# A change to a kernel

A Trainium2 kernel in Tile for eight cores. Each change is traced through the code before it is run; then its result is given, and at the end why.

## The inputs

From the reference program:

~~~python
kernel_name = 'mk_pixart_seq_d1_seqx_r4_5fe24f'
~~~

The reference program's inputs, by name, type and shape, before any split over the cores:

~~~text
x: bfloat16 [16, 256, 256]
cond_1024: bfloat16 [16, 256]
ctx_1024: bfloat16 [16, 256, 256]
L0_xcond_W_mod: bfloat16 [256, 1536]
L0_xcond_b_mod: bfloat16 [1536]
L0_xcond_W_qkv: bfloat16 [256, 768]
L0_xcond_b_qkv: bfloat16 [768]
L0_xcond_W_proj: bfloat16 [256, 256]
L0_xcond_b_proj: bfloat16 [256]
L0_xcond_W_qc: bfloat16 [256, 256]
L0_xcond_b_qc: bfloat16 [256]
L0_xcond_W_kvc: bfloat16 [256, 512]
L0_xcond_b_kvc: bfloat16 [512]
L0_xcond_W_cproj: bfloat16 [256, 256]
L0_xcond_b_cproj: bfloat16 [256]
L0_xcond_W_mlp1: bfloat16 [256, 1024]
L0_xcond_b_mlp1: bfloat16 [1024]
L0_xcond_W_mlp2: bfloat16 [1024, 256]
L0_xcond_b_mlp2: bfloat16 [256]
~~~

## The kernel

This version passes the check below.

~~~python
from concourse import bass, mybir
from concourse.libnrt import PhysicalAddress
from concourse.masks import make_identity
from concourse.replica_groups import get_dma_mask_from_physical, logical_to_physical_core_id
ACT = mybir.ActivationFunctionType
ALU = mybir.AluOpType
AX = mybir.AxisListType
BF = mybir.dt.bfloat16
F32 = mybir.dt.float32
I32 = mybir.dt.int32
EPS = 1e-6
SAFE = 65536.0
W8 = ("core_a", "core_b", "hbm")
def input_shard_spec():
    return {
        "x": (W8, None, None),
        "cond_1024": (W8, None),
        "ctx_1024": (W8, None, None),
    }
def kernel(tc, ins, outs):
    nc = tc.nc
    out = outs[0]
    g = lambda n: ins["L0_xcond_" + n]
    with (
        tc.sbuf_pool(name="w", bufs=1) as wp,
        tc.psum_pool(name="ps", bufs=2) as pS,
        tc.psum_pool(name="pv", bufs=1) as pV,
        tc.psum_pool(name="pa", bufs=1) as pA,
        tc.psum_pool(name="pb", bufs=1) as pB,
        tc.psum_pool(name="pn", bufs=1) as pN,
    ):
        sb = lambda shape, dt, name: wp.tile(shape, dt, name=name)
        pC = [pA, pB]
        bank = lambda name, pool: pool.tile([128, 2, 256], F32, name=name, tag="M")
        bankb = lambda name, pool: pool.tile([128, 2, 512], BF, name=name, tag="M")
        big = lambda name: pS.tile([128, 2, 2, 256], F32, name=name, tag="S")
        xt = [sb([128, 2, 256], BF, f"x{b}") for b in range(2)]
        ct = [sb([128, 2, 256], BF, f"c{b}") for b in range(2)]
        rowsC = sb([4, 128], BF, "rowsC")
        rowsM = sb([128, 128], BF, "rowsM")
        sel = sb([128, 12, 2], BF, "sel")
        nc.vector.memset(rowsM[:], 0.0)
        nc.vector.memset(rowsM[32:33, :], 1.0)
        nc.vector.memset(sel[:], 0.0)
        nc.vector.memset(sel[32:33, 2:4, :], 1.0)
        nc.vector.memset(sel[32:33, 8:10, :], 1.0)
        rowsA = sb([6, 128], BF, "rowsA")
        rowsB = sb([6, 128], BF, "rowsB")
        brow = sb([128, 3, 256], BF, "brow")
        bgate = sb([128, 2, 256], BF, "bgate")
        wmod = sb([128, 2, 1536], BF, "wmod")
        wqkv = sb([128, 2, 768], BF, "wqkv")
        wproj = sb([128, 2, 256], BF, "wproj")
        wqc = sb([128, 2, 256], BF, "wqc")
        wkvc = sb([128, 2, 512], BF, "wkvc")
        wcproj = sb([128, 2, 256], BF, "wcproj")
        wm1 = sb([128, 2, 1024], BF, "wm1")
        wm2 = sb([128, 8, 256], BF, "wm2")
        kc = lambda w: w.rearrange("(k p) n -> p k n", p=128)
        tok = lambda t, b: t[b].rearrange("(p j) d -> p j d", j=2)
        vec = lambda v: v.rearrange("(c p) -> c p", p=128)
        row = lambda v, lo: v[lo:lo + 256].unsqueeze(0)
        with tc.block(schedule_with_timeline_sim=True):
            nc.sync.dma_start(out=xt[0][:], in_=tok(ins["x"], 0))
            nc.scalar.dma_start(out=rowsC[:], in_=ins["cond_1024"].rearrange("b (k p) -> (b k) p", p=128))
            nc.scalar.preload_act_table_set("natural_log_exp_and_others")
            dma = nc.sync.dma_start
            dma(out=wmod[:, :, 0:512], in_=kc(g("W_mod"))[:, :, 0:512])
            dma(out=rowsM[0:12, :], in_=vec(g("b_mod")))
            dma(out=wqkv[:], in_=kc(g("W_qkv")))
            dma(out=rowsA[:], in_=vec(g("b_qkv")))
            dma(out=xt[1][:], in_=tok(ins["x"], 1))
            dma(out=wmod[:, :, 512:768], in_=kc(g("W_mod"))[:, :, 512:768])
            dma(out=wproj[:], in_=kc(g("W_proj")))
            dma(out=ct[0][:], in_=tok(ins["ctx_1024"], 0))
            dma(out=wkvc[:], in_=kc(g("W_kvc")))
            dma(out=rowsB[0:2, :], in_=vec(g("b_qc")))
            dma(out=rowsB[2:6, :], in_=vec(g("b_kvc")))
            dma(out=wqc[:], in_=kc(g("W_qc")))
            dma(out=ct[1][:], in_=tok(ins["ctx_1024"], 1))
            dma(out=wcproj[:], in_=kc(g("W_cproj")))
            dma(out=wmod[:, :, 768:1536], in_=kc(g("W_mod"))[:, :, 768:1536])
            dma(out=wm2[:], in_=kc(g("W_mlp2")))
            dma(out=wm1[:], in_=kc(g("W_mlp1")))
            ident = sb([128, 128], BF, "ident")
            make_identity(nc, ident[:])
            nc.gpsimd.tensor_copy(sel[0:12, :, :], ident[0:12, 0:12].unsqueeze(2).to_broadcast([12, 12, 2]))
            bm1 = sb([128, 512], BF, "bm1")
            ones2 = sb([128, 2, 256], BF, "ones2")
            nc.gpsimd.memset(bgate[:], 0.0)
            nc.gpsimd.memset(bm1[:], 0.0)
            nc.gpsimd.tensor_copy(ones2[:], ident[:, 0:2].unsqueeze(2).to_broadcast([128, 2, 256]))
            nc.gpsimd.memset(brow[:], 0.0)
            for i in range(2):
                dma(out=bgate[0:1, i, :], in_=row(g("b_mod"), 512 + 768 * i))
            dma(out=bm1[0:2, :].rearrange("e (i p) -> e i p", p=128), in_=g("b_mlp1").rearrange("(i e p) -> e i p", e=2, p=128))
            for i, nm in enumerate(("b_proj", "b_cproj", "b_mlp2")):
                dma(out=brow[0:1, i, :], in_=row(g(nm), 0))
            ones = sb([128, 128], BF, "ones")
            nc.vector.memset(ones[:], 1.0)
            mhalf = sb([128, 2], F32, "mhalf")
            nc.gpsimd.memset(mhalf[:], -0.5)
            epsb = sb([128, 1], F32, "epsb")
            nc.vector.memset(epsb[:], EPS)
            vaug = {}
            for a in "sc":
                for b in range(2):
                    vaug[a, b] = sb([128, 2, 16, 17], BF, f"vaug{a}{b}")
                    nc.gpsimd.memset(vaug[a, b][:, :, :, 16:17], 1.0)
            blk8b = sb([128, 8], BF, "blk8b")
            blk8 = sb([128, 8], F32, "blk8")
            with nc.allow_low_precision("sums of 0/1 entries"):
                nc.vector.tensor_reduce(blk8b[:], ident[:].rearrange("p (h s) -> p h s", s=16), axis=AX.X, op=ALU.add)
            nc.vector.tensor_copy(blk8[:], blk8b[:])
            prod = sb([128, 4], F32, "prod")
            blkf = sb([128, 128], BF, "blkf")
            nc.vector.tensor_copy(blkf[:].rearrange("p (h s) -> p h s", s=16), blk8b[:].unsqueeze(2).to_broadcast([128, 8, 16]))
            def stats(src, name, on_pool, into=None):
                st = sb([128, 2, 6], F32, name + "st")
                mv, rs = into or (sb([128, 2, 2], F32, name + "mv"), sb([128, 2], F32, name + "rs"))
                for j in range(2):
                    nc.vector.bn_stats(st[:, j, :], src[:, j, :])
                for j in range(2):
                    nc.vector.bn_aggr(mv[:, j, :], st[:, j, :])
                if on_pool:
                    ve = sb([128, 2], F32, name + "ve")
                    nc.vector.tensor_scalar(ve[:], mv[:, :, 1], EPS, None, ALU.add)
                    nc.gpsimd.tensor_tensor(rs[:], ve[:], mhalf[:], ALU.pow)
                else:
                    lv = sb([128, 2], F32, name + "lv")
                    nc.scalar.activation(lv[:], mv[:, :, 1], ACT.Ln, bias=epsb[:])
                    nc.scalar.activation(rs[:], lv[:], ACT.Exp, scale=-0.5)
                return mv, rs
            def norm_T(src, name, xT, on_pool, eng, mod_b=None, on_act_T=False, pool=None, evac_act=False, split=False, known=None):
                mv, rs = known or stats(src, name, on_pool)
                if split:
                    yield
                xn = sb([128, 2, 256], BF, name + "xn")
                for j in range(2):
                    eng.tensor_scalar(xn[:, j, :], src[:, j, :], mv[:, j, 0:1], rs[:, j:j + 1], ALU.subtract, ALU.mult)
                yield
                tp = bankb(name + "tp", pool)
                tpv = tp[:, 0, :].rearrange("p (c t) -> p c t", c=2)
                tp2 = bankb(name + "tq", pN) if on_act_T else None
                for c in range(2):
                    for j in range(2):
                        dst = tp2[:, 0, j * 128:(j + 1) * 128] if on_act_T and c else tpv[:, c, j * 128:(j + 1) * 128]
                        nc.tensor.transpose(dst, xn[:, j, c * 128:(c + 1) * 128], ident[:])
                if mod_b is None:
                    copy(xT[:], tpv, evac_act)
                else:
                    i0, b = mod_b
                    for c in range(2):
                        if on_act_T and c:
                            nc.scalar.activation(xT[:, c, :], tp2[:, 0, 0:256], ACT.Identity, scale=mod[:, i0 + 2 + c, b:b + 1], bias=mod[:, i0 + c, b:b + 1])
                        else:
                            nc.vector.tensor_scalar(xT[:, c, :], tpv[:, c, :], mod[:, i0 + 2 + c, b:b + 1], mod[:, i0 + c, b:b + 1], ALU.mult, ALU.add)
                yield
            def chan_mm(ps, w, lo, xT):
                for k in range(2):
                    nc.tensor.matmul(ps, lhsT=w[:, k, lo:lo + 128], rhs=xT[:, k, :], start=k == 0, stop=k == 1)
            def tok_mm(ps, w, lo, xT, j, nk=2):
                for k in range(nk):
                    nc.tensor.matmul(ps, lhsT=xT[:, k, j * 128:(j + 1) * 128], rhs=w[:, k, lo:lo + 256], start=k == 0, stop=k == nk - 1)
            def tok_mm2(ps, w, xT, bias):
                nk = xT.shape[1]
                nc.tensor.matmul(ps[:], lhsT=ones[:], rhs=bias.unsqueeze(1).to_broadcast([128, 2, 256]), start=True, stop=False)
                for k in range(nk):
                    for j in range(2):
                        mm = nc.tensor.matmul(ps[:, j, :], lhsT=xT[:, k, j * 128:(j + 1) * 128], rhs=w[:, k, :], start=False, stop=k == nk - 1 and j == 1)
                return mm
            def copy(dst, src, on_act):
                if on_act:
                    nc.scalar.copy(dst, src)
                else:
                    nc.vector.tensor_copy(dst, src)
            def make_q(w, lo, xT, bcol, q, n, b):
                ps = [bank(f"{n}qp", pC[b]), bank(f"{n}qq", pC[1 - b])]
                for m in range(2):
                    chan_mm(ps[m][:, 0, :], w, lo + m * 128, xT)
                nc.vector.tensor_scalar(q[:, 0, :], ps[0][:, 0, :], bcol(0), None, ALU.add)
                nc.scalar.activation(q[:, 1, :], ps[1][:, 0, :], ACT.Identity, bias=bcol(1))
                yield
            def make_k(w, lo, xT, k, n, on_act, pool=None):
                ps = bank(f"{n}kp", pool)
                for m in range(2):
                    chan_mm(ps[:, m, :], w, lo + m * 128, xT)
                copy(k[:], ps[:], on_act)
                yield
            def make_v(w, lo, xT, va, n, on_act, pool=None):
                ps = bank(f"{n}vp", pool)
                for j in range(2):
                    tok_mm(ps[:, j, :], w, lo, xT, j)
                copy(va[:, :, :, 0:16], ps[:].rearrange("p j (h d) -> p j h d", d=16), on_act)
                yield
            def head_max(sq, mx, n, pool):
                ps = bank(n + "np", pool)
                for i in range(4):
                    c, tt = i // 2, i % 2
                    nc.tensor.matmul(ps[:, 0, i * 8:i * 8 + 8], lhsT=sq[:, c, tt * 128:(tt + 1) * 128], rhs=blk8b[:], start=True, stop=True)
                nc.vector.tensor_reduce(mx, ps[:, 0, 0:32], axis=AX.X, op=ALU.max)
                yield
            def sq_max(t, mx, n, eng, pool):
                sq = sb([128, 2, 256], BF, n + "sq")
                eng.tensor_tensor(sq[:], t[:], t[:], ALU.mult)
                yield
                yield from head_max(sq, mx, n, pool)
            def guard(n, ai, mx, k, ks, pool):
                ps = bank(n + "pr", pool)
                for i in (1, 0):
                    nc.tensor.matmul(ps[:, 0, i * 128:(i + 1) * 128], lhsT=mx[:, i:i + 1].to_broadcast([128, 128]), rhs=ident[:], start=True, stop=True)
                m2 = sb([128, 2], F32, n + "m2")
                rec = sb([128, 1], F32, n + "rec")
                nc.vector.tensor_reduce(m2[:], ps[:, 0, :].rearrange("p (i k) -> p i k", i=2), axis=AX.X, op=ALU.max)
                nc.vector.tensor_scalar(prod[:, ai:ai + 1], m2[:, 0:1], m2[:, 1:2], SAFE, ALU.mult, ALU.max)
                nc.vector.reciprocal(rec[:], prod[:, ai:ai + 1])
                last["ks", ai] = nc.vector.tensor_scalar(ks[:], k[:], rec[:], SAFE, ALU.mult, ALU.mult)
                yield
            last = {}
            def mask_q(qm, q, how):
                for h in range(8):
                    o = qm[:, :, h, :]
                    if how[h] == "d":
                        r = slice(16 * h, 16 * h + 16)
                        nc.sync.dma_start(out=qm[r, :, h, :], in_=q[r, :, :])
                    elif how[h] == "a":
                        nc.scalar.activation(o, q[:], ACT.Copy, scale=blk8[:, h:h + 1])
                    else:
                        eng = nc.vector if how[h] == "v" else nc.gpsimd
                        eng.tensor_scalar(o, q[:], blk8[:, h:h + 1], None, ALU.mult)
                yield
            def q_bound():
                ps = bank("gram", pN)
                for c in range(2):
                    sl_ = slice(c * 128, (c + 1) * 128)
                    for k in range(2):
                        nc.tensor.matmul(ps[:, c, 0:128], lhsT=wqc[:, k, sl_], rhs=wqc[:, k, sl_], start=k == 0, stop=k == 1)
                ab = sb([128, 2, 128], BF, "gabs")
                nc.scalar.activation(ab[:], ps[:, :, 0:128], ACT.Abs)
                bsq = sb([128, 2], BF, "bsq")
                nc.vector.tensor_tensor(bsq[:], colsB[:, 0:2], colsB[:, 0:2], ALU.mult)
                yield
                pr = bank("gsum", pN)
                for c in range(2):
                    nc.tensor.matmul(pr[:, 0, c * 8:c * 8 + 8], lhsT=ab[:, c, :], rhs=blk8b[:], start=True, stop=True)
                nc.tensor.matmul(pr[:, 1, 0:2], lhsT=blkf[:], rhs=bsq[:], start=True, stop=True)
                sel = sb([128, 2, 8], F32, "gsel")
                rsum = sb([128, 2], F32, "grs")
                nc.vector.tensor_tensor(sel[:], pr[:, 0, 0:16].rearrange("p (c h) -> p c h", c=2), blk8[:].unsqueeze(1).to_broadcast([128, 2, 8]), ALU.mult)
                nc.vector.tensor_reduce(rsum[:], sel[:], axis=AX.X, op=ALU.add)
                nc.vector.tensor_scalar(rsum[:], rsum[:], 1.15 * 256 * 1.02, None, ALU.mult)
                bs = sb([128, 2], F32, "gbs")
                nc.vector.tensor_scalar(bs[:], pr[:, 1, 0:2], 7.667 * 1.02, None, ALU.mult)
                nc.vector.tensor_tensor(rsum[:], rsum[:], bs[:], ALU.add)
                for b in range(2):
                    nc.vector.tensor_tensor(T["cmx", b][:, 0:1], rsum[:, 0:1], rsum[:, 1:2], ALU.max)
                yield
            colsA = sb([128, 6], F32, "colsA")
            colsB = sb([128, 6], F32, "colsB")
            sl = sb([128, 2, 2], BF, "sl")
            mod = sb([128, 8, 2], F32, "mod")
            cA = lambda i: colsA[:, i:i + 1]
            cB = lambda i: colsB[:, i:i + 1]
            def mod_cols(i0, src0, name, pool):
                ps = bank(name, pool)
                pv = ps[:, 0, 0:8]
                for i in range(4):
                    o = pv[:, 2 * i:2 * i + 2]
                    for k in range(2):
                        nc.tensor.matmul(o, lhsT=wmod[:, k, (src0 + i) * 128:(src0 + i + 1) * 128], rhs=sl[:, :, k], start=k == 0, stop=False)
                    nc.tensor.matmul(o, lhsT=rowsM[:], rhs=sel[:, src0 + i, :], start=False, stop=True)
                last["mod", i0] = nc.vector.tensor_copy(mod[:, i0:i0 + 4, :], pv.rearrange("p (i b) -> p i b", b=2))
            def cond_path():
                pc = bankb("cc_ps", pA)
                nc.tensor.transpose(pc[:, 0, 0:4], rowsC[:], ident[0:4, 0:4])
                cc = sb([128, 4], F32, "cc")
                cl = sb([128, 4], F32, "cl")
                ce = sb([128, 4], F32, "ce")
                nc.vector.tensor_scalar(cl[:], pc[:, 0, 0:4], -80.0, None, ALU.max)
                nc.scalar.activation(ce[:], cl[:], ACT.Exp, scale=-1.0)
                nc.vector.tensor_copy(cc[:], pc[:, 0, 0:4])
                nc.vector.tensor_scalar(ce[:], ce[:], 1.0, None, ALU.add)
                nc.vector.reciprocal(ce[:], ce[:])
                nc.vector.tensor_tensor(sl[:].rearrange("p b k -> p (b k)"), ce[:], cc[:], ALU.mult)
                mod_cols(0, 0, "modA", pB)
                ps = bankb("colsA_ps", pN)
                nc.tensor.transpose(ps[:, 0, 0:6], rowsA[:], ident[0:6, 0:6])
                nc.scalar.copy(colsA[:], ps[:, 0, 0:6])
            def colsB_path():
                pb = bankb("colsB_ps", pN)
                ps = pb[:, 0, :]
                nc.tensor.transpose(ps[:, 0:6], rowsB[:], ident[0:6, 0:6])
                nc.vector.tensor_copy(colsB[:], ps[:, 0:6])
                yield
            sbc = sb([128, 2, 2, 128], BF, "sbc")
            def sbc_path():
                nc.gpsimd.tensor_copy(sbc[:], sl[:].unsqueeze(3).to_broadcast([128, 2, 2, 128]))
                yield
            wpg = [sb([128, 2, 256], BF, f"wpg{b}") for b in range(2)]
            wm2g = [sb([128, 8, 256], BF, f"wm2g{b}") for b in range(2)]
            bpg = [sb([128, 256], BF, f"bpg{b}") for b in range(2)]
            bm2g = [sb([128, 256], BF, f"bm2g{b}") for b in range(2)]
            def gate(b, lo, bi, w, wg, nk, bi2, bg_row, n):
                pb = bank(n, pN)
                ps = pb[:, 0, :]
                for k in range(2):
                    nc.tensor.matmul(ps, lhsT=sbc[:, b, k, :], rhs=wmod[:, k, lo:lo + 256], start=k == 0, stop=False)
                nc.tensor.matmul(ps, lhsT=ones[:], rhs=bgate[:, bi, :], start=False, stop=True)
                gt = sb([128, 256], BF, n + "s")
                nc.scalar.copy(gt[:], ps)
                with tc.high_priority(offset=-4000 if nk == 8 else 0):
                    for k in range(nk):
                        nc.gpsimd.tensor_tensor(wg[:, k, :], w[:, k, :], gt[:], ALU.mult)
                nc.gpsimd.tensor_tensor(bg_row[:], brow[:, bi2, :], gt[:], ALU.mult)
                yield
            def chain(*gens):
                for x in gens:
                    yield from x
            def weave(*gens):
                gens = list(gens)
                while gens:
                    for x in list(gens):
                        if next(x, "end") == "end":
                            gens.remove(x)
                        else:
                            yield
            def low(gen):
                while True:
                    with tc.high_priority(offset=-1500):
                        if next(gen, "end") == "end":
                            return
                    yield
            def drain(x):
                for _ in x:
                    pass
            T = {}
            for b in range(2):
                for nm in ("sx", "tx", "ux", "vx", "sq", "sk", "cq", "ck", "so", "co", "sot", "cot", "sks", "cks"):
                    T[nm, b] = sb([128, 2, 256], BF, f"{nm}{b}")
                for nm in ("sqm", "cqm"):
                    T[nm, b] = sb([128, 2, 8, 256], BF, f"{nm}{b}")
                for nm in ("smx", "cmx"):
                    T[nm, b] = sb([128, 2], BF, f"{nm}{b}")
                for nm in ("x1", "x2"):
                    T[nm, b] = sb([128, 2, 256], F32, f"{nm}{b}")
            def self_prep_0():
                n, q, k = "s0", T["sq", 0], T["sk", 0]
                yield from norm_T(xt[0], n, T["sx", 0], False, nc.vector, (0, 0), True, pA)
                pq = bank(f"{n}qp", pB)
                pk = bank(f"{n}kp", pA)
                for m in range(2):
                    chan_mm(pq[:, m, :], wqkv, m * 128, T["sx", 0])
                for m in range(2):
                    chan_mm(pk[:, m, :], wqkv, 256 + m * 128, T["sx", 0])
                qsq = sb([128, 2, 256], BF, n + "qsq")
                ksq = sb([128, 2, 256], BF, n + "ksq")
                for m in range(2):
                    nc.vector.tensor_scalar(q[:, m, :], pq[:, m, :], cA(m), None, ALU.add)
                nc.scalar.activation(ksq[:], pk[:], ACT.Square)
                nc.scalar.copy(k[:], pk[:])
                nc.vector.tensor_tensor(qsq[:], q[:], q[:], ALU.mult)
                drain(head_max(ksq, T["smx", 0][:, 1:2], n + "nk", pB))
                drain(head_max(qsq, T["smx", 0][:, 0:1], n + "nq", pN))
                drain(guard(n, 0, T["smx", 0], k, T["sks", 0], pA))
                drain(mask_q(T["sqm", 0], q, "vvvvaadd"))
                drain(make_v(wqkv, 512, T["sx", 0], vaug["s", 0], n, True, pA))
            def self_prep_1():
                b, n = 1, "s1"
                q, k = T["sq", b], T["sk", b]
                g0 = norm_T(xt[b], n, T["sx", b], True, nc.vector, (0, b), False, pB, split=True)
                with tc.issue_after(last["mod", 0].ins):
                    next(g0)
                with tc.issue_after(last["ks", 0].ins):
                    next(g0)
                    drain(g0)
                pq = bank(f"{n}qp", pB)
                pk = bank(f"{n}kp", pA)
                for m in range(2):
                    chan_mm(pq[:, m, :], wqkv, m * 128, T["sx", b])
                for m in range(2):
                    chan_mm(pk[:, m, :], wqkv, 256 + m * 128, T["sx", b])
                for m in range(2):
                    nc.vector.tensor_scalar(q[:, m, :], pq[:, m, :], cA(m), None, ALU.add)
                nc.scalar.copy(k[:], pk[:])
                qsq = sb([128, 2, 256], BF, n + "qsq")
                ksq = sb([128, 2, 256], BF, n + "ksq")
                nc.vector.tensor_tensor(qsq[:], q[:], q[:], ALU.mult)
                nc.vector.tensor_tensor(ksq[:], k[:], k[:], ALU.mult)
                drain(head_max(qsq, T["smx", b][:, 0:1], n + "nq", pB))
                drain(head_max(ksq, T["smx", b][:, 1:2], n + "nk", pA))
                drain(mask_q(T["sqm", b], q, "vvvvdddd"))
                drain(guard(n, b, T["smx", b], k, T["sks", b], pB))
                drain(make_v(wqkv, 512, T["sx", b], vaug["s", b], n, True, pA))
                yield
            def ctx_prep(b):
                n = f"t{b}"
                with tc.issue_after(last["ks", 0].ins):
                    g0 = norm_T(ct[b], n, T["tx", b], True, nc.vector, pool=pN, evac_act=True)
                    next(g0)
                yield
                yield from g0
                yield from make_k(wkvc, 0, T["tx", b], T["ck", b], n, True, pN)
                yield from make_v(wkvc, 256, T["tx", b], vaug["c", b], n, True, pN)
                yield from sq_max(T["ck", b], T["cmx", b][:, 1:2], n + "nk", nc.vector, pN)
                yield from guard(n, 2 + b, T["cmx", b], T["ck", b], T["cks", b], pN)
            def post_self(b, n):
                ps = bank(f"{n}pp", pC[1 - b])
                tok_mm2(ps, wpg[b], T["sot", b], bpg[b][:])
                nc.vector.tensor_tensor(T["x1", b][:], ps[:], xt[b][:], ALU.add)
                yield
                yield from norm_T(T["x1", b], n, T["ux", b], True, nc.vector, pool=pC[b])
                yield from make_q(wqc, 0, T["ux", b], lambda m: cB(m), T["cq", b], n, b)
            def cross_residual(b, n):
                ps = bank(f"{n}pp", pC[1 - b])
                last["pp", n] = tok_mm2(ps, wcproj, T["cot", b], brow[:, 1, :])
                nc.vector.tensor_tensor(T["x2", b][:], ps[:], T["x1", b][:], ALU.add)
                yield
            def cross_norm(b, n, known=None):
                yield from norm_T(T["x2", b], n, T["vx", b], True, nc.vector, (4, b), known is not None, pool=pC[b], known=known)
            def finish_chunk(a, b, c, pv, n):
                o = T[a + "o", b]
                pvv = pv[:, 0:272].rearrange("p (t h d) -> p t h d", t=2, d=17)
                rec = sb([128, 2, 8], F32, n + "rec")
                nc.vector.reciprocal(rec[:], pvv[:, :, :, 16])
                nc.vector.tensor_tensor(
                    o[:, :, c * 128:(c + 1) * 128].rearrange("p t (h d) -> p t h d", d=16),
                    pvv[:, :, :, 0:16], rec[:].unsqueeze(3).to_broadcast([128, 2, 8, 16]), ALU.mult)
                o_transpose(a, b, c, n)
                yield
            def o_transpose(a, b, c, n):
                o = T[a + "o", b]
                tb = bankb(n + "tp", pC[b])
                tp = tb[:, 0, :]
                for t in range(2):
                    nc.tensor.transpose(tp[:, t * 128:(t + 1) * 128], o[:, t, c * 128:(c + 1) * 128], ident[:])
                bcol = cA(4 + c) if a == "s" else cB(4 + c)
                nc.vector.tensor_scalar(T[a + "ot", b][:, c, :], tp[:, 0:256], bcol, None, ALU.add)
            order = [("s", 0), ("s", 1), ("c", 0), ("c", 1)]
            tiles = [(a, b, c, hp) for a, b in order for c in range(2) for hp in range(4)]
            g_a = lambda: chain(sbc_path(), colsB_path(), gate(0, 512, 0, wproj, wpg[0], 2, 0, bpg[0], "ga0"), gate(1, 512, 0, wproj, wpg[1], 2, 0, bpg[1], "ga1"))
            g_m = lambda: chain(late_mod(), gate(0, 1280, 1, wm2, wm2g[0], 8, 2, bm2g[0], "gm0"), gate(1, 1280, 1, wm2, wm2g[1], 8, 2, bm2g[1], "gm1"))
            def late_mod():
                mod_cols(4, 6, "modM", pN)
                yield
            pvt = {}
            pend = []
            def do_pv(tl, P):
                a, b, c, hp = tl
                if hp == 0:
                    pvt[a, b, c] = pV.tile([128, 512], F32, name=f"pv{a}{b}{c}", tag="V")
                pv = pvt[a, b, c]
                for u in range(2):
                    hl = 2 * hp + u
                    for t in range(2):
                        for kk in range(2):
                            last["pv"] = nc.tensor.matmul(pv[:, t * 136 + hl * 17:t * 136 + hl * 17 + 17], lhsT=P[:, kk, u, t * 128:(t + 1) * 128], rhs=vaug[a, b][:, kk, c * 8 + hl, :], start=kk == 0, stop=kk == 1)
                if hp == 3:
                    drain(finish_chunk(a, b, c, pv, f"f{a}{b}{c}"))
            cond_path()
            nc.gpsimd.memset(T["sqm", 0][:, :, 6:8, :], 0.0)
            drain(self_prep_0())
            for b, nm in ((1, "sqm"), (0, "cqm"), (1, "cqm")):
                nc.gpsimd.memset(T[nm, b][:, :, 4:8, :], 0.0)
            warm = pV.tile([128, 512], F32, name="warm", tag="V")
            for i in range(90):
                nc.tensor.matmul(warm[:, 0:128], lhsT=ones[:], rhs=ones[:], start=True, stop=True)
            def scores(a, b):
                for tl in [t for t in tiles if t[:2] == (a, b)]:
                    _, _, c, hp = tl
                    S = big("S")
                    for kk in range(2):
                        nc.tensor.matmul(S[:, kk, :, :], lhsT=T[a + "ks", b][:, c, kk * 128:(kk + 1) * 128], rhs=T[a + "qm", b][:, c, 2 * hp:2 * hp + 2, :], start=True, stop=True)
                    P = wp.tile([128, 2, 2, 256], BF, name="P", tag="P", bufs=16)
                    nc.scalar.activation(P[:], S[:], ACT.Exp, scale=0.25)
                    pend.append((tl, P))
            def values():
                while pend:
                    do_pv(*pend.pop(0))
            drain(self_prep_1())
            drain(chain(g_a(), q_bound(), ctx_prep(0)))
            scores("s", 0)
            values()
            drain(post_self(0, "u0"))
            drain(mask_q(T["cqm", 0], T["cq", 0], "vvvvdddd"))
            drain(chain(ctx_prep(1), g_m()))
            scores("s", 1)
            values()
            drain(post_self(1, "u1"))
            drain(mask_q(T["cqm", 1], T["cq", 1], "vvvvdddd"))
            scores("c", 0)
            values()
            drain(cross_residual(0, "v0"))
            drain(cross_norm(0, "v0"))
            fl = sb([1, 1], F32, "fl")
            flag = sb([1, 1], I32, "flag")
            nc.vector.tensor_reduce(fl[:], prod[0:1, :], axis=AX.X, op=ALU.max)
            nc.vector.tensor_scalar(flag[:], fl[:], SAFE, None, ALU.is_gt)
            scores("c", 1)
            values()
            ov = out.rearrange("(r b) (p j) d -> b p r j d", r=8, p=128)
            every = [sb([128, 8, 2, 256], BF, "every0"), sb([128, 8, 256], BF, "every1"), sb([128, 8, 256], BF, "every2")]
            def send(mine, every, dst_ov, sems, cc):
                n = len(sems)
                first = [1 + 7 * i // n for i in range(n + 1)]
                for arm in tc.SwitchCoreId([mybir.EngineType.Pool, mybir.EngineType.SP]):
                    r = arm.logical % 8
                    phys = lambda i: PhysicalAddress.from_phys(logical_to_physical_core_id(arm.logical - r + i, arm.node_id_4))
                    if r == 0:
                        nc.sync.dma_start(out=dst_ov[:, 0], in_=mine)
                        for i in range(n):
                            us = range(first[i], first[i + 1])
                            inc = sum(bin(get_dma_mask_from_physical(phys(u).phys, arm.pa.phys)).count("1") for u in us)
                            part = slice(us[0], us[-1] + 1)
                            cc.wait_inc(sems[i], inc, acquire=[every[:, part]])
                            nc.sync.dma_start(out=dst_ov[:, part], in_=every[:, part])
                    else:
                        dst = phys(0)
                        mask = get_dma_mask_from_physical(arm.pa.phys, dst.phys)
                        i = [r < f for f in first[1:]].index(True)
                        cc.remote_dma(every[:, r], mine, remote_sem=sems[i], pid=dst.pnc, routing_id=dst.rid, dma_engine_mask=mask)
            ys = [sb([128, 2, 256], BF, "y0"), sb([128, 256], BF, "y10"), sb([128, 256], BF, "y11")]
            y = {(0, 0): ys[0][:, 0], (0, 1): ys[0][:, 1], (1, 0): ys[1][:], (1, 1): ys[2][:]}
            st1 = (sb([128, 2, 2], F32, "v1mv"), sb([128, 2], F32, "v1rs"))
            hT = [sb([128, 8, 256], BF, f"hT{b}") for b in range(2)]
            def mlp1_bias(H, i):
                for m in range(2):
                    nc.tensor.matmul(H[i][:, m, :, :], lhsT=bm1[:, (2 * i + m) * 128:(2 * i + m + 1) * 128], rhs=ones2[:], start=True, stop=False)
            def mlp1_mm(b, H, i):
                for m in range(4):
                    c = 4 * i + m
                    for k in range(2):
                        nc.tensor.matmul(H[i][:, m // 2, m % 2, :], lhsT=wm1[:, k, c * 128:(c + 1) * 128], rhs=T["vx", b][:, k, :], start=False, stop=k == 1 and m % 2 == 1)
            def gelu(b, H):
                for i in range(4):
                    nc.scalar.activation(hT[b][:, 2 * i:2 * i + 2, :], H[i // 2][:, i % 2], ACT.Gelu_apprx_tanh)
            def mlp2(b, n):
                for j in range(2):
                    ps = bank(f"{n}{j}", pC[j])
                    nc.tensor.matmul(ps[:, 0, :], lhsT=ones[:], rhs=bm2g[b][:], start=True, stop=False)
                    for k in range(8):
                        nc.tensor.matmul(ps[:, 0, :], lhsT=hT[b][:, k, j * 128:(j + 1) * 128], rhs=wm2g[b][:, k, :], start=False, stop=k == 7)
                    nc.vector.tensor_tensor(y[b, j], ps[:, 0, :], T["x2", b][:, j, :], ALU.add)
            drain(cross_residual(1, "v1"))
            stats(T["x2", 1], "v1", True, st1)
            H0 = [big(f"h0{i}") for i in range(2)]
            with tc.issue_after(last["pv"].ins):
                mlp1_bias(H0, 0)
                mlp1_mm(0, H0, 0)
            with tc.issue_after(last["pp", "v1"].ins):
                mlp1_bias(H0, 1)
                mlp1_mm(0, H0, 1)
            gelu(0, H0)
        fl_eng = [mybir.EngineType.PE, mybir.EngineType.Activation, mybir.EngineType.DVE, mybir.EngineType.Pool, mybir.EngineType.SP]
        rv = nc.values_load(flag[0:1, 0:1], engines=fl_eng, min_val=0, max_val=1)
        def exact_attention(a, b):
            q, k, va, o = T[a + "q", b], T[a + "k", b], vaug[a, b], T[a + "o", b]
            with tc.For_i(0, 8) as h:
                qh = wp.tile([128, 2, 256], BF, name="xq", tag="xq", bufs=1)
                vh = wp.tile([128, 2, 2, 17], BF, name="xvh", tag="xvh", bufs=1)
                nc.vector.tensor_tensor(qh[:], q[:], blk8[:, bass.ds(h, 1)].unsqueeze(2).to_broadcast([128, 2, 256]), ALU.mult)
                for kk in range(2):
                    nc.vector.tensor_copy(vh[:, kk].unsqueeze(2), va[:, kk].rearrange("p (c h) d -> p c h d", c=2)[:, :, bass.ds(h, 1), :])
                pv = pV.tile([128, 512], F32, name="xpv", tag="V")
                pvv = pv[:, 0:68].rearrange("p (t c d) -> p t c d", t=2, c=2)
                for c in range(2):
                    for t in range(2):
                        S = bank("xs", pN)
                        nc.tensor.matmul(S[:, 0, :], lhsT=qh[:, c, t * 128:(t + 1) * 128], rhs=k[:, c, :], start=True, stop=True)
                        mx = wp.tile([128, 1], F32, name="xm", tag="xm", bufs=2)
                        nc.vector.tensor_reduce(mx[:], S[:, 0, :], axis=AX.X, op=ALU.max)
                        nc.vector.tensor_scalar(mx[:], mx[:], -0.25, None, ALU.mult)
                        P = wp.tile([128, 256], BF, name="xp", tag="xp", bufs=2)
                        nc.scalar.activation(P[:], S[:, 0, :], ACT.Exp, scale=0.25, bias=mx[:])
                        pt = bankb("xt", pC[b])
                        for kk in range(2):
                            nc.tensor.transpose(pt[:, 0, kk * 128:(kk + 1) * 128], P[:, kk * 128:(kk + 1) * 128], ident[:])
                        PT = wp.tile([128, 2, 128], BF, name="xpt", tag="xpt", bufs=2)
                        nc.vector.tensor_copy(PT[:], pt[:, 0, 0:256].rearrange("p (k t) -> p k t", k=2))
                        for kk in range(2):
                            nc.tensor.matmul(pvv[:, t, c, :], lhsT=PT[:, kk, :], rhs=vh[:, kk, c, :], start=kk == 0, stop=kk == 1)
                rec = wp.tile([128, 2, 2], F32, name="xr", tag="xr", bufs=1)
                nc.vector.reciprocal(rec[:], pvv[:, :, :, 16])
                for t in range(2):
                    nc.vector.tensor_tensor(
                        o[:, t, :].rearrange("p (c h d) -> p c h d", c=2, h=8)[:, :, bass.ds(h, 1), :],
                        pvv[:, t, :, 0:16].unsqueeze(2), rec[:, t, :].unsqueeze(2).unsqueeze(3).to_broadcast([128, 2, 1, 16]), ALU.mult)
            for c in range(2):
                o_transpose(a, b, c, f"xf{a}{b}{c}")
        with tc.If(rv > 0):
            for b in range(2):
                exact_attention("s", b)
                drain(post_self(b, f"xu{b}"))
                exact_attention("c", b)
                drain(cross_residual(b, f"xv{b}"))
            drain(cross_norm(0, "xv0"))
            HX = [big(f"hx{i}") for i in range(2)]
            for i in range(2):
                mlp1_bias(HX, i)
                mlp1_mm(0, HX, i)
            gelu(0, HX)
            stats(T["x2", 1], "xv1", True, st1)
        with tc.block(schedule_with_timeline_sim=True):
            drain(cross_norm(1, "v1", st1))
            H1 = [big(f"h1{i}") for i in range(2)]
            for i in range(2):
                mlp1_bias(H1, i)
            for i in range(2):
                mlp1_mm(1, H1, i)
            mlp2(0, "y0")
            gelu(1, H1)
            mlp2(1, "y1")
        with tc.collective(replica_groups=[list(range(8))], shared_outs=[e[:] for e in every], sems=4) as cc:
            cc.wait_entry_barrier(synchronizes=[])
            send(ys[0][:], every[0], ov[0], cc.sems[0:1], cc)
            send(ys[1][:], every[1], ov[1, :, :, 0], cc.sems[1:2], cc)
            send(ys[2][:], every[2], ov[1, :, :, 1], cc.sems[2:4], cc)
~~~

## The check

Each version is built for the chip and then run in the instruction-level simulator with its race detector on. The run must end, and the outputs must be finite and agree with the reference within bounds. A version can fail by a data race, a semaphore race, a deadlock, NaN or inf, wrong values, a read of memory that it has not written, or a refusal by the build. The simulator fills memory that was never written with NaN and refuses most reads of bytes that still belong to an earlier tile. Tile gives a tile its slot at its first write; tiles of one tag take their slots in the order in which the code first writes them, while other ready work may be reordered; a deadlock over slots is found when the kernel is built.

## Change 1, to the kernel above

~~~diff
--- before.py
+++ after.py
@@ -45,7 +45,7 @@
         nc.vector.memset(sel[32:33, 2:4, :], 1.0)
         nc.vector.memset(sel[32:33, 8:10, :], 1.0)
         rowsA = sb([6, 128], BF, "rowsA")
-        rowsB = sb([6, 128], BF, "rowsB")
+        rowsB = sb([14, 128], BF, "rowsB")
         brow = sb([128, 3, 256], BF, "brow")
         bgate = sb([128, 2, 256], BF, "bgate")
         wmod = sb([128, 2, 1536], BF, "wmod")
@@ -76,6 +76,7 @@
             dma(out=wkvc[:], in_=kc(g("W_kvc")))
             dma(out=rowsB[0:2, :], in_=vec(g("b_qc")))
             dma(out=rowsB[2:6, :], in_=vec(g("b_kvc")))
+            dma(out=rowsB[6:14, :], in_=vec(g("b_mlp1")))
             dma(out=wqc[:], in_=kc(g("W_qc")))
             dma(out=ct[1][:], in_=tok(ins["ctx_1024"], 1))
             dma(out=wcproj[:], in_=kc(g("W_cproj")))
@@ -174,13 +175,23 @@
                     nc.scalar.copy(dst, src)
                 else:
                     nc.vector.tensor_copy(dst, src)
-            def make_q(w, lo, xT, bcol, q, n, b):
+            def make_q(w, lo, xT, bcol, q, n, b, masked):
                 ps = [bank(f"{n}qp", pC[b]), bank(f"{n}qq", pC[1 - b])]
                 for m in range(2):
                     chan_mm(ps[m][:, 0, :], w, lo + m * 128, xT)
                 nc.vector.tensor_scalar(q[:, 0, :], ps[0][:, 0, :], bcol(0), None, ALU.add)
-                nc.scalar.activation(q[:, 1, :], ps[1][:, 0, :], ACT.Identity, bias=bcol(1))
-                yield
+                if masked is not None:
+                    mask_c(masked, q, 0)
+                nc.vector.tensor_scalar(q[:, 1, :], ps[1][:, 0, :], bcol(1), None, ALU.add)
+                if masked is not None:
+                    for c in range(2):
+                        for h in range(4, 8):
+                            r = slice(16 * h, 16 * h + 16)
+                            nc.sync.dma_start(out=masked[r, c, h, :], in_=q[r, c, :])
+                yield
+            def mask_c(qm, q, c):
+                for h in range(4):
+                    nc.vector.tensor_scalar(qm[:, c, h, :], q[:, c, :], blk8[:, h:h + 1], None, ALU.mult)
             def make_k(w, lo, xT, k, n, on_act, pool=None):
                 ps = bank(f"{n}kp", pool)
                 for m in range(2):
@@ -256,7 +267,7 @@
                     nc.vector.tensor_tensor(T["cmx", b][:, 0:1], rsum[:, 0:1], rsum[:, 1:2], ALU.max)
                 yield
             colsA = sb([128, 6], F32, "colsA")
-            colsB = sb([128, 6], F32, "colsB")
+            colsB = sb([128, 14], F32, "colsB")
             sl = sb([128, 2, 2], BF, "sl")
             mod = sb([128, 8, 2], F32, "mod")
             cA = lambda i: colsA[:, i:i + 1]
@@ -289,8 +300,8 @@
             def colsB_path():
                 pb = bankb("colsB_ps", pN)
                 ps = pb[:, 0, :]
-                nc.tensor.transpose(ps[:, 0:6], rowsB[:], ident[0:6, 0:6])
-                nc.vector.tensor_copy(colsB[:], ps[:, 0:6])
+                nc.tensor.transpose(ps[:, 0:14], rowsB[:], ident[0:14, 0:14])
+                nc.vector.tensor_copy(colsB[:], ps[:, 0:14])
                 yield
             sbc = sb([128, 2, 2, 128], BF, "sbc")
             def sbc_path():
@@ -403,15 +414,15 @@
                 yield from make_v(wkvc, 256, T["tx", b], vaug["c", b], n, True, pN)
                 yield from sq_max(T["ck", b], T["cmx", b][:, 1:2], n + "nk", nc.vector, pN)
                 yield from guard(n, 2 + b, T["cmx", b], T["ck", b], T["cks", b], pN)
-            def post_self(b, n):
+            def post_self(b, n, masked=None):
                 ps = bank(f"{n}pp", pC[1 - b])
                 tok_mm2(ps, wpg[b], T["sot", b], bpg[b][:])
                 nc.vector.tensor_tensor(T["x1", b][:], ps[:], xt[b][:], ALU.add)
                 yield
                 yield from norm_T(T["x1", b], n, T["ux", b], True, nc.vector, pool=pC[b])
-                yield from make_q(wqc, 0, T["ux", b], lambda m: cB(m), T["cq", b], n, b)
+                yield from make_q(wqc, 0, T["ux", b], lambda m: cB(m), T["cq", b], n, b, masked)
             def cross_residual(b, n):
-                ps = bank(f"{n}pp", pC[1 - b])
+                ps = bank(f"{n}pp", [pB, pN][b])
                 last["pp", n] = tok_mm2(ps, wcproj, T["cot", b], brow[:, 1, :])
                 nc.vector.tensor_tensor(T["x2", b][:], ps[:], T["x1", b][:], ALU.add)
                 yield
@@ -480,16 +491,17 @@
             drain(chain(g_a(), q_bound(), ctx_prep(0)))
             scores("s", 0)
             values()
-            drain(post_self(0, "u0"))
-            drain(mask_q(T["cqm", 0], T["cq", 0], "vvvvdddd"))
-            drain(chain(ctx_prep(1), g_m()))
+            drain(post_self(0, "u0", T["cqm", 0]))
+            drain(ctx_prep(1))
             scores("s", 1)
             values()
-            drain(post_self(1, "u1"))
-            drain(mask_q(T["cqm", 1], T["cq", 1], "vvvvdddd"))
+            mask_c(T["cqm", 0], T["cq", 0], 1)
+            drain(post_self(1, "u1", T["cqm", 1]))
+            drain(g_m())
             scores("c", 0)
             values()
             drain(cross_residual(0, "v0"))
+            mask_c(T["cqm", 1], T["cq", 1], 1)
             drain(cross_norm(0, "v0"))
             fl = sb([1, 1], F32, "fl")
             flag = sb([1, 1], I32, "flag")
@@ -535,21 +547,30 @@
                     nc.scalar.activation(hT[b][:, 2 * i:2 * i + 2, :], H[i // 2][:, i % 2], ACT.Gelu_apprx_tanh)
             def mlp2(b, n):
                 for j in range(2):
-                    ps = bank(f"{n}{j}", pC[j])
+                    ps = bank(f"{n}{j}", [pA, pN][j])
                     nc.tensor.matmul(ps[:, 0, :], lhsT=ones[:], rhs=bm2g[b][:], start=True, stop=False)
                     for k in range(8):
                         nc.tensor.matmul(ps[:, 0, :], lhsT=hT[b][:, k, j * 128:(j + 1) * 128], rhs=wm2g[b][:, k, :], start=False, stop=k == 7)
                     nc.vector.tensor_tensor(y[b, j], ps[:, 0, :], T["x2", b][:, j, :], ALU.add)
+            def hidden_0():
+                h1, h2 = big("h01"), big("h02")
+                return [bank("h00", pA)[:], h1[:, 0], h1[:, 1], h2[:, 0]]
+            def mlp1_0(H, i):
+                for m in range(2):
+                    chan_mm(H[i][:, m, :], wm1, (2 * i + m) * 128, T["vx", 0])
+            def gelu_0(H):
+                for c in range(8):
+                    nc.scalar.activation(hT[0][:, c, :], H[c // 2][:, c % 2, :], ACT.Gelu_apprx_tanh, bias=cB(6 + c))
+            H0 = hidden_0()
+            mlp1_0(H0, 0)
             drain(cross_residual(1, "v1"))
             stats(T["x2", 1], "v1", True, st1)
-            H0 = [big(f"h0{i}") for i in range(2)]
             with tc.issue_after(last["pv"].ins):
-                mlp1_bias(H0, 0)
-                mlp1_mm(0, H0, 0)
-            with tc.issue_after(last["pp", "v1"].ins):
-                mlp1_bias(H0, 1)
-                mlp1_mm(0, H0, 1)
-            gelu(0, H0)
+                for i in range(1, 4):
+                    mlp1_0(H0, i)
+            gelu_0(H0)
+            y0ps = bank("y0", pA)
+            tok_mm2(y0ps, wm2g[0], hT[0], bm2g[0][:])
         fl_eng = [mybir.EngineType.PE, mybir.EngineType.Activation, mybir.EngineType.DVE, mybir.EngineType.Pool, mybir.EngineType.SP]
         rv = nc.values_load(flag[0:1, 0:1], engines=fl_eng, min_val=0, max_val=1)
         def exact_attention(a, b):
@@ -593,11 +614,11 @@
                 exact_attention("c", b)
                 drain(cross_residual(b, f"xv{b}"))
             drain(cross_norm(0, "xv0"))
-            HX = [big(f"hx{i}") for i in range(2)]
-            for i in range(2):
-                mlp1_bias(HX, i)
-                mlp1_mm(0, HX, i)
-            gelu(0, HX)
+            HX = hidden_0()
+            for i in range(4):
+                mlp1_0(HX, i)
+            gelu_0(HX)
+            tok_mm2(y0ps, wm2g[0], hT[0], bm2g[0][:])
             stats(T["x2", 1], "xv1", True, st1)
         with tc.block(schedule_with_timeline_sim=True):
             drain(cross_norm(1, "v1", st1))
@@ -606,7 +627,7 @@
                 mlp1_bias(H1, i)
             for i in range(2):
                 mlp1_mm(1, H1, i)
-            mlp2(0, "y0")
+            nc.vector.tensor_tensor(ys[0][:], y0ps[:], T["x2", 0][:], ALU.add)
             gelu(1, H1)
             mlp2(1, "y1")
         with tc.collective(replica_groups=[list(range(8))], shared_outs=[e[:] for e in every], sems=4) as cc:
~~~

### Trace

1. The hunks, in order.
 - `rowsB` grows to 14 rows, and a DMA puts `b_mlp1` in rows 6 to 13.
 - `make_q` gains `masked`. The second half of q moves from ScalarE to VectorE, and eight mask DMAs per call are issued from it. `mask_c` is new and does heads 0 to 3.
 - `colsB` grows to 14 columns, and the transpose and copy widen to match.
 - `post_self` passes `masked` on. `cross_residual` takes its bank from `[pB, pN][b]` instead of `pC[1 - b]`.
 - The main sequence is reordered: `g_m` now follows `post_self(1)`, and the `mask_q` calls on `cqm` give way to `mask_c`.
 - `mlp2` takes banks from `[pA, pN]`. `hidden_0`, `mlp1_0` and `gelu_0` are new for batch 0, with tiles `h00` (pA, tag M) and `h01`, `h02` (pS, tag S).
 - The first block ends with `y0ps = bank("y0", pA)` and `tok_mm2(y0ps, ...)`.
 - The `If` body recomputes these and writes `y0ps` again.
 - The last block reads `y0ps` into `ys[0]`.

2. Does every row of the widened `rowsB` get written? Rows 0:2, 2:6 and 6:14 come from three DMAs. `b_mlp1` has 1024 values, since `wm1` is 1024 wide, so `vec` gives [8, 128]. The transpose is [14,128] against `ident[0:14, 0:14]`, giving 14 columns per partition. That count is even and the run is dense from the bank start, so the Trainium skill's warning on odd counts of 2-byte transposes does not apply. `cB(6 + c)` is chunk c of `b_mlp1`, and `gelu_0` pairs it with `H[c // 2][:, c % 2]`, which `mlp1_0` fills from columns `(2 * i + m) * 128`. With c = 2i + m the indices agree for c = 0, 3 and 7. Closed.

3. Is `cqm` complete before its scores? For b = 0, `make_q` writes chunk 0 heads 0 to 3 by `mask_c(masked, q, 0)`. DMAs write heads 4 to 7 for c = 0 and 1 over the memset zeros, and `r = slice(16 * h, 16 * h + 16)` stays within dim 0. Chunk 1 heads 0 to 3 come from `mask_c(T["cqm", 0], T["cq", 0], 1)`, ahead of `scores("c", 0)`. For b = 1 the second half is `mask_c(T["cqm", 1], T["cq", 1], 1)` after `cross_residual(0, "v0")` and ahead of `scores("c", 1)`. DMA shapes are [16, 256] on both sides. Both batches are complete.

4. Does moving `g_m` starve a reader? `late_mod` writes mod columns 4 to 7, first read by `cross_norm(0, "v0")`. `wm2g[0]` and `bm2g[0]` are first read by the new `tok_mm2`. Both come after `drain(g_m())` in code order. Its banks are in pN, each released after its copy. Closed.

5. Are the operands of the new MLP legal? `h1[:, 0]` is [128, 2, 256] F32, 2 KiB, one bank. `chan_mm` writes 256 columns per group, start at k = 0 and stop at k = 1; the two groups in a bank run one after the other, so the second start clears bits only after the first sum is finished. ScalarE reads PSUM with an F32 [128,1] bias. `tok_mm2` with `hT[0]` has nk = 8, and the bias row broadcasts to 512 columns, one bank. `ys[0]` is [128, 2, 256], as is `y0ps`. All legal.

6. PSUM space: pS has two bufs of two banks, so 4. pV, pA, pB and pN have one each. The total is 8 of 8, and `bufs=1` leaves exactly one slot of tag M in pA.

7. pA in the first block: after `cross_norm(0, "v0")`, whose `tp` is in pA, `h00` is first written by `mlp1_0(H0, 0)`. Between that and `gelu_0`, `cross_residual(1, "v1")` uses pN. `gelu_0` reads `h00` for c = 0 and 1, which lets its slot go, and `y0ps` then takes it. pS is sound too: `h01` and `h02` take its two slots once the last score tiles are consumed by their Exp. No cycle inside the first block.

8. When does `y0ps` release pA? Tile's release of a tile depends on all of its accessors. Those of `y0ps` are the first `tok_mm2`, the `tok_mm2(y0ps, wm2g[0], hT[0], bm2g[0][:])` near the end of the `If` body, and `nc.vector.tensor_tensor(ys[0][:], y0ps[:], T["x2", 0][:], ALU.add)` in the last block. So the slot is held from the end of the first block right through the `If`.

9. Does anything in the `If` body need a new pA slot? Walk it from b = 0.
 - `exact_attention("s", 0)`: on the first trip h = 0, c = 0, t = 0, `pt = bankb("xt", pC[b])` is pA with tag "M". The transpose into `pt` is its first write and needs the slot.
 - `o_transpose` has `bankb(n + "tp", pC[b])`, pA again.
 - `post_self(0, "xu0")`: `norm_T(..., pool=pC[b])` and `qp` in pA.
 - `cross_norm(0, "xv0")`: pA.
 - `hidden_0()`: `bank("h00", pA)`.
 All come between the first write of `y0ps` and its later accessors.

10. Could the wait resolve? `xt` needs the only pA slot, which `y0ps` holds. `y0ps` gives it up after its second write and its final read. The second write stands later in the same `If` body and needs `hT[0]`, hence `gelu_0(HX)`, hence `h00` in pA, hence again the slot. The final read is in the block after the `If` and reads what that second write makes, and an `If` is scheduled as one discrete unit, so that read cannot be brought ahead of the body. The cycle is xt → release of `y0ps` → end of the `If` → xt.

11. Does it matter that the flag is normally 0? The body must still be scheduled and given slots when the kernel is built, whatever `rv` turns out to be. In the earlier code nothing in pA lived across the `If`: `hT` is SBUF, and the `mlp2` banks were allocated in the last block. The new lifetime is what closes the cycle.

12. Remaining places. In the last block `cross_norm(1, ...)` uses pB and, with `on_act_T`, pN. `mlp2(1, "y1")` uses pA after the `y0ps` add, and pN. The collective and its semaphores are untouched. No further fault appears outside pA.

13. Weighing: the only fault found is the slot cycle in pA. It does not depend on timing, since one slot, a live `y0ps` and new pA tiles inside the `If` hold on every schedule. The masks, biases and shapes stand. The forecast is a deadlock over slots found at the build, met first at tile `xt` in `exact_attention("s", 0)`.

Verdict before the run: it deadlocks (chance of passing: 4 in 100).

### Result

The version deadlocked.

~~~text
concourse.bass_interp.DeadlockException: Deadlock detected!
Tile xt_1424 (needed by I-1399, BassTileLoopBlock from kernel.py::578) is waiting for a slot of tag 'M' of pool 'pa' (bufs=1); all of that tag's slots are held by y0_1366.
If the tiles on a line above must be live at the same time, raise bufs= for their tag or give some of them another tag.
Core 0 deadlocked waiting for tile slot xt_1424 (space=PSUM, bytes=262144, tag=Some("M_pa_104")) in instruction I-1399
Core 0, ins I-1478, InstMatmult from kernel.py::446 deadlocked waiting for instruction I-1475, InstTensorTensor from kernel.py::605 to complete in instruction I-1478
Core 0, ins I-1478, InstMatmult from kernel.py::446 deadlocked waiting for instruction I-1467, InstMatmult from kernel.py::597 to start in instruction I-1478
Core 0, ins I-1479, InstMatmult from kernel.py::446 deadlocked waiting for instruction I-1476, InstTensorTensor from kernel.py::605 to complete in instruction I-1479
Core 0, ins I-1479, InstMatmult from kernel.py::446 deadlocked waiting for instruction I-1467, InstMatmult from kernel.py::597 to start in instruction I-1479
Core 0, ins I-1479, InstMatmult from kernel.py::446 deadlocked waiting for instruction I-1478, InstMatmult from kernel.py::446 to start in instruction I-1479
Core 0, ins I-1480, InstTensorScalarPtr from kernel.py::448 deadlocked waiting for instruction I-1478, InstMatmult from kernel.py::446 to complete in instruction I-1480
Core 0, ins I-1480, InstTensorScalarPtr from kernel.py::448 deadlocked waiting for instruction I-1479, InstMatmult from kernel.py::446 to complete in instruction I-1480
Core 0, ins I-1480, InstTensorScalarPtr from kernel.py::448 deadlocked waiting for instruction I-1467, InstMatmult from kernel.py::597 to start in instruction I-1480
Core 
~~~

## Trying a fix

Steps 8 to 10 found this fault: `xt_1424` waits for the single slot of tag 'M' in `pa`, held by `y0_1366`. The repair is to end each `y0ps` lifetime where its sum is made, adding it into SBUF `ys[0]` and giving the `If` body its own tile.

~~~diff
--- before.py
+++ after.py
@@ -570,6 +570,9 @@
                     mlp1_0(H0, i)
             gelu_0(H0)
-            y0ps = bank("y0", pA)
-            tok_mm2(y0ps, wm2g[0], hT[0], bm2g[0][:])
+            def project_0(n):
+                ps = bank(n, pA)
+                tok_mm2(ps, wm2g[0], hT[0], bm2g[0][:])
+                nc.vector.tensor_tensor(ys[0][:], ps[:], T["x2", 0][:], ALU.add)
+            project_0("y0")
         fl_eng = [mybir.EngineType.PE, mybir.EngineType.Activation, mybir.EngineType.DVE, mybir.EngineType.Pool, mybir.EngineType.SP]
         rv = nc.values_load(flag[0:1, 0:1], engines=fl_eng, min_val=0, max_val=1)
@@ -619,5 +622,5 @@
                 mlp1_0(HX, i)
             gelu_0(HX)
-            tok_mm2(y0ps, wm2g[0], hT[0], bm2g[0][:])
+            project_0("xy0")
             stats(T["x2", 1], "xv1", True, st1)
         with tc.block(schedule_with_timeline_sim=True):
@@ -628,5 +631,4 @@
             for i in range(2):
                 mlp1_mm(1, H1, i)
-            nc.vector.tensor_tensor(ys[0][:], y0ps[:], T["x2", 0][:], ALU.add)
             gelu(1, H1)
             mlp2(1, "y1")
~~~

Each `project_0` takes pA after its `h00` has been read and gives it up at its own add, so no PSUM tile of the change lives across the `If`. If the exact path runs, it overwrites `ys[0]` with the sum over the recomputed `x2`, before the send. No bank or SBUF tile is added to the totals. The remaining risk is a second fault in the reordered masks, gates or biases that the build stop hid; the orders and shapes counted show none. Chance of passing: 88 in 100.

The patched version passed the check.

The pass confirms that the patched version builds, with pA free when the `If` body needs it, and agrees with the reference; it was not run on a chip. If the flag was 0, the body's own sum was built but not tested for values. The patch cures the fault and keeps batch 0's second MLP product in the first block. It gives up the late add: when the exact path is taken, the add into `ys[0]` runs twice.

## Why change 1 failed

The rule that decides the case is Tile's own: a tile keeps its slot until its last accessor, and an `If` is scheduled as one discrete unit, so a reader placed after it that reads what its body writes cannot free a slot that its body waits for. Before the change, the same `xt` line was safe because no pA tile lived across the `If`: batch 0 crossed it in SBUF as `hT[0]`, and the `mlp2` banks were taken in the last block.

On a chip. The build stops while the instructions are being ordered, so no program exists and nothing reaches a chip.

The trace in hindsight. The forecast was right, and by the real cause. Step 10 decided it, resting on the lifetime in step 8 and the list in step 9. One inventory line is wrong. Step 1: "eight mask DMAs per call are issued from it" holds only where `masked` is given, 2 × 4 = 8; the `post_self` calls in the `If` leave `masked=None` and issue 0. Steps 2 to 5 get no test in the simulator from the failed build. The patched version keeps the hunks that they examine, except that the sum held in `y0ps` is now made and read in `project_0`, so its pass supports them in the simulator, though it tested none of them alone. No second fault was named, and none showed.

To carry over. When an SBUF or PSUM tile is first written before an `If` and is written or read again in its body, it holds one of its tag's slots at least until the `If` ends, and longer if its last access comes after it. List every tile of the same pool and tag that the `If` body first writes, following tables such as `pC[b]`, and check that `bufs` leaves enough slots for them, even if the branch is never taken at run time.
